# A change to a kernel

A Trainium2 kernel in raw Bass. Each change is traced through the code before it is run; then its result is given, and at the end why.

## The inputs

The reference program's inputs, by name, type and shape:

~~~text
x: float32 [64, 64, 256]
cond_64: float32 [64, 64]
fside_16xSxS_0: float32 [16, 64, 64]
mask_BxS_bf1: bool [64, 64]
mask_BxS_bk0: bool [64, 64]
L0_cond_g_norm: float32 [256]
L0_cond_Wq: float32 [256, 1024]
L0_cond_Wkv: float32 [256, 128]
L0_cond_q_scale: float32 [64]
L0_cond_k_scale: float32 [64]
L0_cond_null_attn_bias: float32 [16]
L0_cond_w0: float32 [1, 256]
L0_cond_b0: float32 [256]
L0_cond_g0: float32 [256]
L0_cond_w1: float32 [256, 256]
L0_cond_b1: float32 [256]
L0_cond_g1: float32 [256]
L0_cond_w2: float32 [256, 16]
L0_cond_b2: float32 [16]
L0_cond_Wout: float32 [1024, 256]
L0_cond_g_out: float32 [256]
L0_ffn_W_fc: float32 [1024, 256]
L0_ffn_W_proj: float32 [256, 1024]
L1_cond_g_in: float32 [256]
L1_cond_null_attn_bias: float32 [16]
L1_cond_Wq: float32 [256, 1024]
L1_cond_Wkv: float32 [256, 128]
L1_cond_Wo: float32 [1024, 256]
L1_cond_g_out: float32 [256]
L1_ffn_g1: float32 [256]
L1_ffn_g2: float32 [256]
L1_ffn_Wq: float32 [256, 256]
L1_ffn_Wkc: float32 [64, 256]
L1_ffn_Wvc: float32 [64, 256]
L1_ffn_Wo: float32 [256, 256]
L1_ffn_Wr: float32 [8, 256]
L1_ffn_expert_bias: float32 [8]
L1_ffn_sW1: float32 [256, 256]
L1_ffn_sW2: float32 [256, 256]
L1_ffn_sW3: float32 [256, 256]
L1_ffn_eW1: float32 [8, 256, 256]
L1_ffn_eW2: float32 [8, 256, 256]
L1_ffn_eW3: float32 [8, 256, 256]
~~~

## The kernel

This version passes the check below. Parts that the changes do not touch are left out, as marked.

~~~python
from contextlib import ExitStack
import concourse.bass as bass
import numpy as np
from concourse import mybir
F32 = mybir.dt.float32
F32R = mybir.dt.float32r
BF16 = mybir.dt.bfloat16
U8 = mybir.dt.uint8
I32 = mybir.dt.int32
ALU = mybir.AluOpType
ACT = mybir.ActivationFunctionType
AX = mybir.AxisListType
P = 128
SEQS, S, D = 64, 64, 256
TILES = SEQS * S // P
KD = D // P
H, DH = 16, 64
INNER = H * DH
CH = INNER // P
KVN = 2 * DH + H
# ... lines 21 to 30 left out
QBANKS = CH // 2
PAIRS = TILES // G2
HB = 4
CB = HB * DH // P
# ... lines 35 to 49 left out
    one, mem, n = np.float32(1.0), np.float32(0.0), 0
# ... lines 51 to 55 left out
def least_with(n):
    low, high = np.float32(0.0).view(np.int32), np.float32(2.0).view(np.int32)
    while high - low > 1:
        mid = (low + high) // 2
        low, high = (low, mid) if spikes(np.int32(mid).view(np.float32)) >= n else (mid, high)
# ... lines 61 to 67 stand in the diff
        eng.wait_ge(sem, n)
def spread(t, par):
    return 32 * (t - par) + 64
def v_there(done, t):
    return 64 * ((done + t) // VV + 1)
def live(t):
    return not isinstance(t, int) or 0 <= t < TILES
# ... lines 75 to 114 left out
def build(nc, a, out):
    ctx = ExitStack()
    with ctx:
        base = -(-nc.sbuf_base // 64) * 64
        place = {}
        def region(name, nbytes, at=None):
# ... lines 121 to 125 left out
        def sb(where, name, shape, dt):
            n = int(np.prod(shape[1:])) * (1 if dt == U8 else 2 if dt == BF16 else 4)
            at, end = place[where]
            place[where][0] = at + -(-n // 32) * 32
            assert place[where][0] <= end, (where, name, place[where][0] - end)
            return nc.alloc_sbuf_tensor_at(name, shape, dt, offset=at)
        K = 1024
# ... lines 133 to 135 left out
        region("const", 12 * K)
        work = region("work", 41 * K)
# ... lines 138 to 141 left out
        region("ffn_work", 41 * K, at=work)
        region("blk_w", 32 * K, at=ffw)
        region("xf_all", 41 * K, at=work)
        assert attw == work + 41 * K
# ... lines 146 to 148 left out
        def sem(name):
            if name not in sems:
                sems[name] = ctx.enter_context(nc.semaphore(name))
            return sems[name]
# ... lines 153 to 157 left out
        psS = ctx.enter_context(nc.psum_tensor("psS", [P, 2, 512], F32))
        psT = ctx.enter_context(nc.psum_tensor("psT", [P, 2, 512], F32))
        psW = ctx.enter_context(nc.psum_tensor("psW", [P, 512], F32))
        psM = ctx.enter_context(nc.psum_tensor("psM", [P, 512], F32))
        ident = sb("const", "ident", [P, P], F32)
        rms_eps = sb("const", "rms_eps", [P, 1], F32)
        ln_eps = sb("const", "ln_eps", [P, 1], F32)
        mhalf = sb("const", "mhalf", [P, 32], F32)
        route_at = place["const"][0]
        mask_w = sb("const", "mask_w", [P, TILES, S // 4], I32)
        negmask = sb("const", "negmask", [P, TILES, S], BF16)
        assert place["const"][0] >= route_at + 6 * K
# ... lines 170 to 175 stand in the diff
        nvcol = sb("const", "nvcol", [P, 1], F32)
        nbias = sb("const", "nbias", [P, H], F32)
        ksc = sb("const", "ksc", [P, 1], F32)
        qsc = sb("const", "qsc", [P, 1], F32)
        ksrow = sb("const", "ksrow", [P, DH], F32)
        qsrow = sb("const", "qsrow", [P, DH], F32)
        tiny = sb("const", "tiny", [P, 8], F32)
        wq = [sb("attw", f"wq{i}", [P, KD, INNER], F32R) for i in range(2)]
        wkvn = [sb("attw", f"wkvn{i}", [P, KD, KVN], F32R) for i in range(2)]
        wout = [sb("attw", f"wout{i}", [P, CH, D], F32R) for i in range(2)]
        st6 = sb("const", "st6", [P, 6], F32)
        mv = [sb("const", f"mv{i}", [P, 2], F32) for i in range(2)]
        vareps = sb("const", "vareps", [P, 1], F32)
        rstd = [sb("const", f"rstd{i}", [P, 1], F32) for i in range(2)]
        kvs = sb("work", "kvs", [P, 2 * DH], F32)
        junk = sb("work", "junk", [P, DH], F32)
        kss = sb("work", "kss", [P, 1], F32)
        kmx = sb("work", "kmx", [P, 1], F32)
        qss = sb("work", "qss", [P, G2, H], F32)
        qmx = [sb("work", f"qmx{i}", [P, G2, H], F32) for i in range(2)]
# ... lines 196 to 202 stand in the diff
        vv = [sb("work", f"vv{i}", [P, 2, DH], F32) for i in range(VV)]
        kT = sb("work", "kT", [P, P], F32)
        m16 = sb("work", "m16", [P, H], F32)
        ex = [sb("work", f"ex{i}", [P, H, S + 1], F32) for i in range(2)]
        den = sb("work", "den", [P, H], F32)
        rden = sb("work", "rden", [P, H], F32)
        pn = sb("work", "pn", [P, H, S], F32)
        pT = sb("work", "pT", [P, CH, P], F32)
        oT = [sb("work", f"oT{i}", [P, CH, P], F32R) for i in range(2)]
        sqT = [sb("work", f"sqT{i}", [P, 2, QT], F32) for i in range(2)]
# ... lines 213 to 215 left out
        qT = [sb(f"qT{i}", f"qT{i}", [P, CH, QT], F32) for i in range(2)]
        xT = [[sb("xT", f"xT{i}{j}", [P, KD, QT], F32R) for j in range(2)] for i in range(2)]
        SS = 512 - G2 * CH
        wfc = [sb("ffw", f"wfc{i}", [P, KD, FF], F32R) for i in range(2)]
        wpr = [sb("ffw", f"wpr{i}", [P, FC, D], F32R) for i in range(2)]
        gout0 = sb("const", "gout0", [P, KD], F32)
# ... lines 222 to 229 left out
        up_bank = (psW[:], psM[:])
        y_bank = (psQ, psS)
# ... lines 232 to 240 left out
        g2col = sb("const", "g2col", [P, KD], F32)
        ebias = sb("const", "ebias", [P, E], F32)
# ... lines 243 to 277 left out
        logits = sb("const", "logits", [P, TILES, E], F32)
        iota8 = sb("const", "iota8", [P, E], F32)
        before_f = sb("const", "before_f", [P, P], F32)
        before = sb("const", "before", [P, P], BF16)
        ones = sb("const", "ones", [P, P], BF16)
        top_w = [sb("const", f"top_w{i}", [P, TILES], F32) for i in range(TOP_K)]
        slots = sb("const", "slots", [1, ROUTED], I32)
# ... lines 285 to 312 left out
        source = sb("const", "source", [P, ROUTED + 8], I32)
        target = sb("const", "target", [P, ROUTED], I32)
# ... lines 315 to 319 left out
        both = [nc.alloc_sbuf_tensor_at(f"both{i}", [P, G4, TOP_K, D], F32, offset=w_at + 24 * K + 8 * K * i) for i in range(GROUPS)]
# ... lines 321 to 324 left out
        lo_kvn = attw + 4 * KD * (2 * INNER + KVN)
        lo_o = attw + 4 * KD * 2 * (INNER + KVN) + 4 * CH * D
        raw_q = nc.alloc_sbuf_tensor_at("raw_q", [P, KD, INNER], F32, offset=lo_q)
        raw_kvn = nc.alloc_sbuf_tensor_at("raw_kvn", [P, KD, KVN], F32, offset=lo_kvn)
        raw_o = nc.alloc_sbuf_tensor_at("raw_o", [P, CH, D], F32, offset=lo_o)
# ... lines 330 to 337 left out
        r_w2 = sb("relpos", "r_w2", [P, KD, H], F32)
        r_rows = {n: sb("relpos", f"r_{n}", [P, D], F32) for n in ("w0", "b0", "g0", "b1", "g1")}
        r_b2 = sb("relpos", "r_b2", [H, 1], F32)
# ... lines 341 to 346 left out
        r_out = sb("relpos", "r_out", [H, P], F32)
        wn_tmp = sb("relpos", "wn_tmp", [P, H, DH], F32)
        rel_dram = nc.dram_tensor("rel_bias", (H, S, P), F32, kind="Internal").ap()
        x_dram = a["x"].rearrange("(t p) d -> p t d", p=P)
        out_dram = out.rearrange("(t p) d -> p t d", p=P)
        LAYERS = (
            dict(n="a", done=0, cosine=True, mask="mask0", g="g_norm", wq="Wq0", wkv="Wkv0", wo="Wout0", nb="nb0"),
            dict(n="c", done=TILES, cosine=False, mask="mask1", g="g_in", wq="Wq1", wkv="Wkv1", wo="Wo1", nb="nb1"),
        )
        LOADED = {"a": 16 * 18, "c": 16 * 12}
        COUNTS = dict(loaded=LOADED["a"], braw=48, causal=2, nk=6 + KD, wn=KD, whi=2 * KD + 1,
                     wlo=2 * KD + 1, mask=1)
        def nth(L, name, n):
            return n + COUNTS[name] if L["done"] else n
        def x_bank(t):
            return psT[:, t, 0:D] if t < 2 else psM[:, 0:D]
        def swapped(v):
# ... lines 364 to 366 left out
        def _(sp):
            def load_layer(L):
                ld = sem("l_loaded")
                sp.dma_start(gcol[:], a[L["g"]].rearrange("(k p) -> p k", p=P), allow_slow_non_contiguous=True).then_inc(ld, 16)
                sp.dma_start(nkb[:], a["null"][0:1, :].to_broadcast([P, DH])).then_inc(ld, 16)
                sp.dma_start(nvb[:], a["null"][1:2, :].to_broadcast([P, DH])).then_inc(ld, 16)
                for half in range(2):
                    sp.dma_start(nvcol[half * DH:(half + 1) * DH, :], a["null"][1:2, :].rearrange("o d -> d o"),
                                 allow_slow_non_contiguous=True).then_inc(ld, 16)
                for b in range(2):
                    sp.dma_start(nbias[b * S:(b + 1) * S, :], a[L["nb"]][b:b + 1, :].to_broadcast([S, H])).then_inc(ld, 16)
                for b in range(2):
                    sp.dma_start(mask_w[b * S:(b + 1) * S, :, :], a[L["mask"]].rearrange("(t b) j -> b t j", b=2)[b:b + 1]
                                 .to_broadcast([S, TILES, S // 4])).then_inc(ld, 16)
                sp.dma_start(raw_q[:], a[L["wq"]].rearrange("(k p) n -> p k n", p=P)).then_inc(ld, 16)
                sp.dma_start(raw_kvn[:, :, 0:2 * DH], a[L["wkv"]].rearrange("(k p) n -> p k n", p=P)).then_inc(ld, 16)
                sp.dma_start(raw_o[:], a[L["wo"]].rearrange("(k p) n -> p k n", p=P)).then_inc(ld, 16)
            def load_ffn(t):
                if t == 2:
                    sp.dma_start(gout0[:], a["g_out0"].rearrange("(k p) -> p k", p=P), allow_slow_non_contiguous=True).then_inc(sem("f_loaded"), 16)
                    sp.dma_start(raw_pr[:], a["Wproj"].rearrange("(k p) n -> p k n", p=P)).then_inc(sem("f_loaded"), 16)
# ... lines 388 to 390 left out
            def load_block(t):
# ... lines 392 to 394 left out
                ld = sem("d_loaded")
                for col, name in ((g1col, "g1"), (g2col, "g2")):
                    sp.dma_start(col[:], a[name].rearrange("(k p) -> p k", p=P), allow_slow_non_contiguous=True).then_inc(ld, 16)
                sp.dma_start(gout1[:], a["g_out1"].rearrange("(o d) -> o d", o=1).to_broadcast([P, D])).then_inc(ld, 16)
                sp.dma_start(ebias[:], a["ebias"].rearrange("(o e) -> o e", o=1).to_broadcast([P, E])).then_inc(ld, 16)
                sp.dma_start(raw_bqkv[:], a["Wqkv"].rearrange("(k p) n -> p k n", p=P)).then_inc(ld, 16)
                sp.dma_start(raw_bwo[:], a["Wo"].rearrange("(k p) n -> p k n", p=P)).then_inc(ld, 16)
                sp.dma_start(bwr[:], a["Wr"].rearrange("(k p) n -> p k n", p=P)).then_inc(ld, 16)
# ... lines 403 to 414 left out
            for half in range(2):
                for row, name in ((ksc, "k_scale"), (qsc, "q_scale")):
                    sp.dma_start(row[half * DH:(half + 1) * DH, :], a[name].rearrange("(d o) -> d o", o=1),
                                 allow_slow_non_contiguous=True).then_inc(sem("l_loaded"), 16)
            for row, name in ((ksrow, "k_scale"), (qsrow, "q_scale")):
                sp.dma_start(row[:], a[name].rearrange("(o d) -> o d", o=1).to_broadcast([P, DH])).then_inc(sem("l_loaded"), 16)
            for name, key in (("w0", "rw0"), ("b0", "rb0"), ("g0", "rg0"), ("b1", "rb1"), ("g1", "rg1")):
                sp.dma_start(r_rows[name][:], a[key].rearrange("(o d) -> o d", o=1).to_broadcast([P, D])).then_inc(sem("rel_loaded"), 16)
# ... lines 423 to 427 left out
            sp.dma_start(rel_dram, r_out[:].unsqueeze(1).to_broadcast([H, S, P])).then_inc(sem("rel_stored"), 16)
            sp.wait_ge(sem("rel_stored"), 16)
            sp.dma_start(bias_t[0:S, :, :], bass.AP(rel_dram.tensor, S - 1, [[P - 1, S], [S * P, H], [1, S]])).then_inc(sem("l_braw"), 16)
            for half in range(2):
                sp.dma_start(swapped(bias_t)[:, :, half, :],
                             bass.AP(rel_dram.tensor, (1 - half) * S * P + S - 1, [[P - 1, S], [2 * S * P, CH], [1, S]])).then_inc(sem("l_braw"), 16)
            spread_v(LAYERS[0], load_ffn)
            sp.wait_ge(sem("const_pool"), CONSTANTS)
# ... lines 436 to 442 stand in the diff
                             a["fside"].rearrange("(c a) i j -> a i c j", a=2)[1 - half]).then_inc(sem("l_braw"), 16)
            spread_v(LAYERS[1], load_block)
            def load_expert(p, slot, done):
                w13 = raw_w[:, slot, 1, 0:2 * KD * D].rearrange("p (k w n) -> p k w n", k=KD, w=2)
# ... lines 447 to 491 left out
        def _(pool):
# ... lines 493 to 496 left out
            nc.gpsimd.memset(rms_eps[:], 1e-6).then_inc(c, 1)
            nc.gpsimd.iota(r_pos[:], pattern=[[0, 1]], base=S - 1, channel_multiplier=-1,
                           allow_small_or_imprecise_dtypes=True).then_inc(c, 1)
            nc.gpsimd.memset(before_f[:], 1.0).then_inc(c, 1)
# ... lines 501 to 510 stand in the diff
                                    pattern=[[-1, P]], channel_multiplier=1).then_inc(c, 1)
            def norm_root(done, t):
                if live(t):
                    pool.wait_ge(sem("t_mv"), done + t + 1)
# ... lines 515 to 528 left out
            def causal(L):
                pool.wait_ge(sem("l_braw"), nth(L, "braw", 48))
                pool.wait_ge(sem("t_rstd"), L["done"] + 4 + 1)
                if L["cosine"]:
                    pool.wait_ge(sem("t_rk"), 1)
                else:
                    pool.wait_ge(sem("f_lo"), FC * GROUPS)
                for half in range(2):
                    v = bias_t[half * S:(half + 1) * S, :, :]
                    nc.gpsimd.affine_select(out=v, in_=v, compare_op=ALU.is_ge, fill=NEG, base=0,
                                            pattern=[[0, H], [-1, S]], channel_multiplier=1).then_inc(sem("l_causal"), 1)
                pool.wait_ge(sem("l_causal"), nth(L, "causal", 2))
            rel_rstd(0)
            def attention(L, between):
                done = L["done"]
                def step(i):
                    t = i - 3
                    if live(t):
                        pool.wait_ge(sem("t_rden"), done + t + 1)
                        reach(pool, sem("t_pTp"), done + t)
# ... lines 549 to 557 stand in the diff
                                                ALU.add).then_inc(sem("t_bm"), 1)
                    t = i
                    if live(t) and L["cosine"]:
                        pool.wait_ge(sem("t_kmx"), t + 1)
# ... lines 562 to 565 left out
                    if live(t) and L["cosine"]:
                        g = t // G2
                        pool.wait_ge(sem("t_qmx"), g + 1)
                        reach(pool, sem("t_snr"), t - 1)
                        nc.gpsimd.tensor_tensor(rq[t % 2][:], qmx[g % 2][:, t % G2, :], mhalf[:, 0:H], ALU.pow).then_inc(sem("t_rq"), 1)
# ... lines 571 to 579 left out
            def ffn_norm(g):
                pool.wait_ge(sem("f_mv"), G4 * g + G4)
                nc.gpsimd.tensor_tensor(fve[:], fmv[:, :, 1], ln_eps[:].to_broadcast([P, G4]), ALU.add).then_inc(sem("f_ve"), 1)
# ... lines 583 to 609 left out
            def block_step(i, par):
                other = (par + 1) % 2
                t = i - 4
                if live(t):
                    pool.wait_ge(sem("t_rden"), BLK + t + 1)
                    reach(pool, sem("t_pTp"), BLK + t)
                    nc.gpsimd.tensor_tensor(bpn[:], be[:], brd[:].unsqueeze(2).to_broadcast([P, HB, S]), ALU.mult).then_inc(sem("t_pn"), 1)
# ... lines 617 to 661 left out
            nc.gpsimd.tensor_tensor(hot_number[:], hot_tile[:], number[:].unsqueeze(2).to_broadcast([P, TOP_K * TILES, ROUTED]),
# ... lines 663 to 678 left out
        def _(act):
            def split_hi(L):
                n = L["n"]
                act.wait_ge(sem("l_loaded"), nth(L, "loaded", LOADED[n]))
                act.wait_ge(sem("l_wn"), nth(L, "wn", KD))
                for k in range(KD):
                    nc.scalar.activation(wkvn[0][:, k, :], raw_kvn[:, k, :], ACT.Copy, scale=gcol[:, k:k + 1]).then_inc(sem("l_whi"), 1)
            def split_q_hi(k):
                nc.scalar.activation(wq[0][:, k, :], raw_q[:, k, :], ACT.Copy, scale=gcol[:, k:k + 1]).then_inc(sem("l_whi"), 1)
            def split_out_hi():
                nc.scalar.activation(wout[0][:], raw_o[:], ACT.Copy).then_inc(sem("l_whi"), 1)
# ... lines 690 to 692 left out
            def rel_transposed(k):
                act.wait_ge(sem("rel_Tp"), k + 1)
                nc.scalar.activation(r_hT[:], psW[:, 0:D], ACT.Copy).then_inc(sem("rel_T"), 1)
            def attention(L, between):
                done = L["done"]
                first_bank = QBANKS * PAIRS * (done // TILES)
                def query_bank(i, cc):
# ... lines 700 to 705 left out
                    ins = nc.scalar.activation(qT[g % 2][:, 2 * n:2 * n + 2, :].rearrange("p c q -> p (c q)"), psQ[:, cc, :], ACT.Copy)
                    if L["cosine"]:
# ... lines 708 to 710 left out
                def step(i):
                    t = i - 1
                    if live(t):
                        act.wait_ge(sem("t_kTp"), done + t + 1)
                        reach(act, sem("t_sp"), done + t)
                        nc.scalar.activation(kT[:], psM[:, 0:P], ACT.Copy, scale=ksc[:, 0:1]).then_inc(sem("t_kT"), 1)
                        if L["cosine"] and t % G2 == 0:
                            act.wait_ge(sem("t_ssm"), i + 1)
                            reach(act, sem("t_qmx"), t // G2)
                            for half, bank in enumerate((psM, psW)):
                                ins = nc.scalar.activation(qss[:].rearrange("p j (c a) -> p j c a", a=2)[:, :, :, half],
                                                           bank[:, SS:512].rearrange("p (j c) -> p j c", c=CH), ACT.Copy)
                            ins.then_inc(sem("t_ssev"), 1)
                    t = i - LATE
                    if live(t):
                        act.wait_ge(sem("t_pTp"), done + t + 1)
                        reach(act, sem("t_pv"), done + t)
                        nc.scalar.activation(pT[:], psT[:].rearrange("p a (c q) -> p (a c) q", q=P), ACT.Copy).then_inc(sem("t_pT"), 1)
# ... lines 729 to 738 stand in the diff
                            nc.scalar.activation(kn[:], psM[:, 0:DH].unsqueeze(1).to_broadcast([P, 2, DH]), ACT.Copy).then_inc(sem("t_kn"), 1)
                        reach(act, sem("t_vp"), done + t)
                        nc.scalar.activation(kvs[:], psM[:, 0:2 * DH], ACT.Copy).then_inc(sem("t_kvs"), 1)
                        if L["cosine"]:
# ... lines 743 to 747 left out
                    if live(t):
                        reach(act, sem("t_wo"), done + t)
                        act.wait_ge(sem("t_pv"), done + t + 1)
                        for b in range(2):
                            nc.scalar.activation(oT[0][:, :, b * S:b * S + S], psS[:, b, :].rearrange("p (c q) -> p c q", q=S),
# ... lines 753 to 760 left out
                    if live(t) and L["cosine"]:
                        act.wait_ge(sem("t_rk"), t + 1)
                        reach(act, sem("t_kTp"), t)
                        nc.scalar.activation(kn[:], kvs[:, 0:DH].unsqueeze(1).to_broadcast([P, 2, DH]), ACT.Copy,
                                             scale=rk[:, 0:1]).then_inc(sem("t_kn"), 1)
                    t = i - LATE
                    if live(t):
                        act.wait_ge(sem("t_wo"), done + t + 1)
                        nc.scalar.activation(O[:, t, :], psW[:, 0:D], ACT.Copy).then_inc(sem("t_oev"), 1)
# ... lines 770 to 773 left out
            def norm_hi(done, t):
                if live(t):
                    g, j = t // G2, t % G2
                    act.wait_ge(sem("t_xTp"), done + t + 1)
                    nc.scalar.activation(xT[g % 2][0][:, :, j * P:j * P + P], x_bank(t).rearrange("p (k q) -> p k q", q=P),
                                         ACT.Copy).then_inc(sem("t_xhi"), 1)
# ... lines 780 to 786 left out
            def second_layer(i):
                if i == -4:
                    rel_silu(1)
                elif i == -3:
                    rel_transposed(1)
                    act.wait_ge(sem("rel_mm"), 2)
                    nc.scalar.activation(r_out[:], psW[0:H, 0:P], ACT.Identity, bias=r_b2[:, 0:1]).then_inc(sem("rel_out"), 1)
                    split_out_hi()
                elif i == TILES - 2:
                    act.wait_ge(sem("f_loaded"), 32)
                    nc.scalar.activation(wpr[0][:], raw_pr[:], ACT.Copy).then_inc(sem("f_whi"), 1)
                elif i == TILES:
                    act.wait_ge(sem("f_loaded"), 48)
                    for k in range(KD):
                        nc.scalar.activation(wfc[0][:, k, :], raw_fc[:, k, :], ACT.Copy, scale=gout0[:, k:k + 1]).then_inc(sem("f_whi"), 1)
# ... lines 802 to 804 left out
            def ffn_in_hi(g, par):
                act.wait_ge(sem("f_cTp"), g + 1)
                reach(act, sem("f_up"), FC * (g - 1))
                nc.scalar.activation(cT[par][0][:], psT[:], ACT.Copy).then_inc(sem("f_chi"), 1)
# ... lines 809 to 812 left out
            def ffn_hi(s, par):
# ... lines 814 to 817 left out
                nc.scalar.activation(hT[par][0][:], hf[par][:], ACT.Copy).then_inc(sem("f_hi"), 1)
            def ffn_out(g, par):
                act.wait_ge(sem("f_dn"), FC * g + FC)
                nc.scalar.activation(cur[:].rearrange("p (a n) -> p a n", a=2), y_bank[par][:], ACT.Copy).then_inc(sem("f_y"), 1)
# ... lines 822 to 844 left out
            def block_weights(i):
                if i == TILES:
                    act.wait_ge(sem("d_loaded"), 16 * 7)
                    for k in range(KD):
                        nc.scalar.activation(bqkv[0][:, k, :], raw_bqkv[:, k, :], ACT.Copy, scale=g1col[:, k:k + 1]).then_inc(sem("d_whi"), 1)
                    nc.scalar.activation(bwo[0][:], raw_bwo[:], ACT.Copy).then_inc(sem("d_whi"), 1)
            attention(LAYERS[1], block_weights)
            act.wait_ge(sem("t_oev"), 2 * TILES)
            def block_step(i, par):
                t = i + 2
                if live(t):
# ... lines 856 to 858 left out
                    nc.scalar.activation(sqj[0][:], O[:, t, :], ACT.Square, scale=float(D) ** -0.5, accum_out=ss1[par][:]).then_inc(sem("d_ss1"), 1)
                t = i - 5
                if live(t):
                    act.wait_ge(sem("t_pv"), BLK + t + 1)
                    reach(act, sem("t_wo"), BLK + t)
                    nc.scalar.activation(boT[0][:], psM[:, 0:D].rearrange("p (k q) -> p k q", q=P), ACT.Copy).then_inc(sem("t_ohi"), 1)
                t = i - 4
                if live(t):
                    act.wait_ge(sem("t_pTp"), BLK + t + 1)
                    reach(act, sem("t_pv"), BLK + t)
                    nc.scalar.activation(bpT[:], psT[:, 1, 0:D].rearrange("p (k q) -> p k q", q=P), ACT.Copy).then_inc(sem("t_pT"), 1)
                t = i - 9
                if live(t):
                    act.wait_ge(sem("d_xfTp"), t + 1)
                    reach(act, sem("d_lgp"), t)
                    nc.scalar.activation(xff[:], psQ[:, 0, D:2 * D].rearrange("p (k q) -> p k q", q=P), ACT.Copy).then_inc(sem("d_xff"), 1)
                t = i - 9
                if live(t):
                    nc.scalar.activation(xf_all[:, t, :], xf[:], ACT.Copy).then_inc(sem("d_xfa"), 1)
# ... lines 878 to 882 left out
                if live(t):
                    act.wait_ge(sem("t_qTp"), t + 1)
                    reach(act, sem("t_sp"), BLK + t)
                    nc.scalar.activation(bqT[:], psT[:, 0, 0:D].rearrange("p (k q) -> p k q", q=P), ACT.Copy).then_inc(sem("t_qT"), 1)
                    nc.scalar.activation(bkT[:], psT[:, 0, D:D + P], ACT.Copy, scale=float(DH) ** -0.5).then_inc(sem("t_kT"), 1)
                t = i - 1
                if live(t):
                    act.wait_ge(sem("t_qp"), 2 * BLK + t + 1)
                    reach(act, sem("t_qTp"), t)
                    nc.scalar.activation(bq[:], psQ[:, 1, 0:D], ACT.Copy).then_inc(sem("t_qn"), 1)
                    nc.scalar.activation(bk[:], psQ[:, 1, D:D + DH].unsqueeze(1).to_broadcast([P, 2, DH]), ACT.Copy).then_inc(sem("t_kn"), 1)
                    nc.scalar.activation(v_all[:, t, :], psQ[:, 1, D + DH:QKV], ACT.Copy).then_inc(sem("t_vp"), 1)
                t = i
                if live(t):
                    act.wait_ge(sem("t_xTp"), BLK + t + 1)
                    reach(act, sem("t_qp"), 2 * BLK + t)
                    nc.scalar.activation(nxT[0][:], psQ[:, 0, 0:D].rearrange("p (k q) -> p k q", q=P), ACT.Copy).then_inc(sem("t_xhi"), 1)
                t = i - 6
                if live(t):
# ... lines 902 to 904 left out
                    nc.scalar.activation(sqj[1][:], O[:, t, :], ACT.Square, scale=float(D) ** -0.5, accum_out=ss2[par][:]).then_inc(sem("d_ss2"), 1)
            pipeline(act, block_step, 4, 10)
            def split_expert(n, part):
# ... lines 908 to 915 left out
                nc.scalar.activation(W[:, slot, 0, third], raw_w[:, slot, 1, third], ACT.Copy,
                                     scale=g2col[:, part:part + 1] if part < KD else 1.0).then_inc(sem("e_whi"), 1)
            def expert_step(i, m, shared=None):
# ... lines 919 to 925 left out
                if kind(t, shared):
                    act.wait_ge(sem("e_xTp"), t + 1)
                    reach(act, sem("e_up"), t - 1)
                    nc.scalar.activation(exT[par][0][:], psM[:, 0:D].rearrange("p (k q) -> p k q", q=P), ACT.Copy).then_inc(sem("e_xhi"), 1)
                t = i - 4
                if kind(t, shared) == "routed":
                    act.wait_ge(sem("e_dn"), t + 1)
                    reach(act, sem(f"e_stored{m}"), stored(t - FIRST, m))
                    nc.scalar.activation(result[m][:], psW[:, 0:D], ACT.Copy).then_inc(sem("e_out"), 1)
                t = i - 3
                if kind(t, shared):
                    act.wait_ge(sem("e_hTp"), t + 1)
                    reach(act, sem("e_dn"), t)
                    nc.scalar.activation(ehT[0][:], psT[:, 0, 0:D].rearrange("p (k q) -> p k q", q=P), ACT.Copy).then_inc(sem("e_hhi"), 1)
# ... lines 940 to 947 left out
            def first_half(i):
                if i in (1, 2):
                    act.wait_ge(sem("r_hot"), 1)
                    k = slice((i - 1) * TILES, i * TILES)
                    nc.scalar.activation(hot_part[:, k, :], hot_tile[:, k, :], ACT.Copy, scale=iota_part[:, 0:1]).then_inc(sem("r_hots"), 1)
# ... lines 953 to 968 left out
        def _(dve):
            def null_key(L):
                n = L["n"]
                dve.wait_ge(sem("l_loaded"), nth(L, "loaded", LOADED[n]))
                nk = sem("l_nk")
                if L["cosine"]:
# ... lines 975 to 991 left out
                for k in range(KD):
# ... lines 993 to 995 left out
                    nc.vector.tensor_tensor(prod, raw_q[:, k, :].rearrange("p (h d) -> p h d", h=H),
                                            nkb[:].unsqueeze(1).to_broadcast([P, H, DH]), ALU.mult).then_inc(nk, 1)
                    dve.wait_ge(nk, nth(L, "nk", (7 if L["cosine"] else 2) + k))
                    nc.vector.tensor_reduce(raw_kvn[:, k, 2 * DH:KVN], prod, AX.X, ALU.add).then_inc(sem("l_wn"), 1)
# ... lines 1000 to 1013 left out
            def masks(L):
                nc.vector.tensor_scalar(negmask[:], mask_w[:].bitcast(U8), -1.0, -NEG, ALU.add, ALU.mult).then_inc(sem("l_mask"), 1)
# ... lines 1016 to 1024 left out
            def attention(L, start, between):
                done = L["done"]
                def step(i):
# ... lines 1028 to 1033 left out
                    if live(t):
                        dve.wait_ge(sem("t_sp"), done + t + 1)
                        reach(dve, sem("t_pn"), done + t - 1)
                        e = ex[t % 2]
                        by_slot = lambda v: v.rearrange("p (c a) j -> p c a j", a=2)
                        scores = psS[:].rearrange("p a (c j) -> p c a j", j=S)
# ... lines 1040 to 1056 stand in the diff
                        dve.wait_ge(sem("t_null"), done + t + 1)
                        nc.vector.tensor_reduce(m16[:], e[:], AX.X, ALU.max).then_inc(sem("t_m0"), 1)
                        dve.wait_ge(sem("t_m0"), done + t + 1)
                        nc.vector.tensor_tensor(e[:], e[:], m16[:].unsqueeze(2).to_broadcast([P, H, S + 1]),
                                                ALU.subtract).then_inc(sem("t_sub"), 1)
                    t = i
                    if live(t):
                        if L["cosine"]:
# ... lines 1065 to 1072 left out
                    if live(t) and L["cosine"] and t % G2 == 0:
# ... lines 1074 to 1083 left out
                    if live(t):
                        for b in range(2):
                            dve.wait_ge(sem("t_ohi"), 2 * (done + t) + b + 1)
                            nc.vector.scalar_tensor_tensor(oT[1][:, :, b * S:b * S + S], psS[:, b, :].rearrange("p (c q) -> p c q", q=S),
# ... lines 1088 to 1101 left out
            dve.wait_ge(sem("const_pool"), CONSTANTS)
# ... lines 1103 to 1147 left out
            def second_layer(i):
                if i == -4:
                    dve.wait_ge(sem("rel_mm"), 1)
                    nc.vector.tensor_tensor(r_h[:], psS[:, 0, 0:D], r_rows["b1"][:], ALU.add).then_inc(sem("rel_chain"), 2)
# ... lines 1152 to 1262 left out
            def block_step(i, par):
# ... lines 1264 to 1292 left out
                if live(t):
                    dve.wait_ge(sem("t_sp"), BLK + t + 1)
                    scores = psS[:, :, 0:CB * S].rearrange("p a (c j) -> p c a j", j=S)
                    nc.vector.tensor_reduce(bm[:].rearrange("p (c a) -> p c a", a=2), scores, AX.X, ALU.max).then_inc(sem("t_m0"), 1)
# ... lines 1297 to 1341 left out
            def route():
# ... lines 1343 to 1346 left out
                dve.wait_ge(sem("const_pool"), CONSTANTS + 6)
# ... lines 1348 to 1405 left out
                nc.vector.tensor_tensor(hot_tile[:], iota_tile[:].unsqueeze(1).to_broadcast([P, TOP_K * TILES, ROUTED]),
                                        pos_tile[:].unsqueeze(2).to_broadcast([P, TOP_K * TILES, ROUTED]), ALU.is_equal).then_inc(sem("r_hot"), 1)
                then(nc.vector.scalar_tensor_tensor(pos_row[:], pos_tile[:], -float(P), places, ALU.mult, ALU.add))
                return ends
            def one_hot_rows(c):
                n = TOP_K * TILES // 4
                q = slice(c * n, c * n + n)
                nc.vector.tensor_tensor(hot_row[:, q, :], iota_row[:].unsqueeze(1).to_broadcast([P, n, P]),
                                        pos_row[:, q].unsqueeze(2).to_broadcast([P, n, P]), ALU.is_equal).then_inc(sem("r_hots"), 1)
# ... lines 1415 to 1496 left out
        def _(pe):
            def attention(L, between):
# ... lines 1499 to 1516 left out
                def query_squares(i):
# ... lines 1518 to 1522 left out
                    for cc in range(2):
                        for h in range(2):
                            for j in range(G2):
                                for half in range(2):
                                    for b in range(2):
                                        at = SS + j * CH + 2 * (n + cc) + h
                                        f = slice(half * DH, half * DH + DH)
                                        mm = nc.tensor.matmul((psM, psW)[half][b * S:b * S + S, at:at + 1],
                                                              sqT[cc][f, h, j * P + b * S:j * P + b * S + S], ind[f, half:half + 1],
                                                              start=True, stop=True, skip_group_check=True)
                    mm.then_inc(sem("t_ssm"), 1)
                def step(i):
                    reach(pe, sem("t_xlo"), done + min(i + 3, TILES))
                    reach(pe, sem("t_kvs"), done + min(i, TILES))
                    if L["cosine"]:
                        query_squares(i)
                    t = i - 1
                    if live(t):
                        pe.wait_ge(sem("t_kn"), done + t + 1)
                        nc.tensor.transpose(psM[:, 0:P], kn[:].rearrange("p a d -> p (a d)"), ident[:]).then_inc(sem("t_kTp"), 1)
                    t = i - LATE
                    if live(t):
                        pe.wait_ge(sem("t_pn"), done + t + 1)
                        reach(pe, sem("t_pT"), done + t)
                        for c in range(CH):
# ... lines 1548 to 1551 left out
                    if live(t):
                        g, at = t // G2, slice(t % G2 * P, t % G2 * P + P)
                        reach(pe, sem("t_kT"), done + t)
                        if L["cosine"]:
                            reach(pe, sem("t_ssev"), (i + 1) // G2)
                        for k in range(KD):
                            for j, (u, w) in enumerate(PASSES):
                                mm = nc.tensor.matmul(psM[:, 0:KVN], xT[g % 2][u][:, k, at], wkvn[w][:, k, :],
# ... lines 1560 to 1563 left out
                    if live(t):
                        pe.wait_ge(sem("t_pT"), done + t + 1)
                        pe.wait_ge(sem(f"t_vv{t % VV}"), v_there(done, t))
                        reach(pe, sem("t_left"), done + min(i - 1, TILES))
                        for b in range(2):
                            for half in range(2):
                                f = slice(half * S, half * S + S)
                                slot = slice((half ^ b) * S, (half ^ b) * S + S)
                                mm = nc.tensor.matmul(psS[f, b, :], vv[t % VV][slot, b, :], pT[slot, :, b * S:b * S + S],
                                                      start=True, stop=True, skip_group_check=True)
# ... lines 1574 to 1579 left out
                    if live(t):
# ... lines 1581 to 1584 left out
                        for u in range(2):
                            if u:
                                pe.wait_ge(sem("t_olo"), 2 * (done + t) + 2)
                            for c in range(CH):
                                for w in range(2 - u):
                                    mm = nc.tensor.matmul(psW[:, 0:D], oT[u][:, c, :], wout[w][:, c, :],
                                                          start=(u == 0 and c == 0 and w == 0), stop=(u == 1 and c == CH - 1))
                        mm.then_inc(sem("t_wo"), 1)
                    t = i - 1
                    if live(t):
                        g, at = t // G2, t % G2 * P
                        reach(pe, sem("t_olo"), 2 * (done + i - LATE + 1) if i >= LATE else 0)
# ... lines 1597 to 1609 stand in the diff
                    if between:
                        between(i)
            pe.wait_ge(sem("const_pool"), CONSTANTS)
            def rel_layer(k):
# ... lines 1614 to 1618 left out
                if k == 0:
                    for c in range(KD):
                        mm = nc.tensor.matmul(psS[:, 0, 0:D], r_hT[:, c, :], r_w1[:, c, :], start=(c == 0), stop=(c == KD - 1))
                    mm.then_inc(sem("rel_mm"), 1)
                else:
                    for c in range(KD):
                        mm = nc.tensor.matmul(psW[0:H, 0:P], r_w2[:, c, :], r_hT[:, c, :], start=(c == 0), stop=(c == KD - 1))
# ... lines 1626 to 1654 left out
            def ffn_down(g, par, f):
# ... lines 1656 to 1659 left out
                for t in range(G4):
                    for j, (u, w) in enumerate(PASSES):
                        mm = nc.tensor.matmul(y_bank[par][:, t // 2, t % 2 * D:t % 2 * D + D], hT[f % 2][u][:, t * P:t * P + P], wpr[w][:, f, :],
                                              start=(f == 0 and j == 0 and t % 2 == 0), stop=(f == FC - 1 and j == 2),
                                              skip_group_check=True)
# ... lines 1665 to 1887 left out
~~~

## The check

Each version is built for the chip and then run in the instruction-level simulator with its race detector on. The run must end, and the outputs must be finite and agree with the reference within bounds. A version can fail by a data race, a semaphore race, a deadlock, NaN or inf, wrong values, a read of memory that it has not written, or a refusal by the build. The simulator fills memory that was never written with NaN and refuses most reads of bytes that still belong to an earlier tile. The race detector takes semaphore waits and drains, with what follows from them, as order. Queue order serves between TensorE's matmuls and transposes, except in the row-tile case below; on another engine it does not order a compute instruction's write after an earlier compute instruction's read, whatever the distance. It also counts as data races, when nothing orders them, two engines on one PSUM bank and 32-partition quadrant, reads included; two matmuls from different row tiles of one tiling mode into one bank and quadrant; and two Pool instructions in which different Q7 cores both read or both write the same 16 partitions, the cores being counted from each operand's start partition. A wait on an engine's compute instruction covers its earlier compute instructions. Most reads of SBUF or PSUM bytes last written under another tensor's name are refused, padding included.

## Change 1, to the kernel above

~~~diff
--- before.py
+++ after.py
@@ -61,7 +61,8 @@
     return float(np.int32(high).view(np.float32))
 LEVELS = [least_with(n + 1) for n in range(LIF_STEPS)]
 BLK = 2 * TILES
-CONSTANTS = 13
+CONSTANTS = 16
+SN = 4
 PASSES = ((0, 0), (0, 1), (1, 0))
 def reach(eng, sem, n):
     if not isinstance(n, int) or n > 0:
@@ -170,6 +171,7 @@
         bias_t = sb("bias", "bias_t", [P, H, S], F32)
         masked = sb("work", "masked_bias", [P, H, S], F32)
         ind = sb("const", "ind", [P, 2], F32)
+        pick = sb("const", "pick", [P, S], BF16)
         gcol = sb("const", "gcol", [P, KD], F32)
         nkb = sb("const", "nkb", [P, DH], F32)
         nvb = sb("const", "nvb", [P, DH], F32)
@@ -196,7 +198,7 @@
         rq = [sb("work", f"rq{i}", [P, H], F32) for i in range(2)]
         rk = sb("work", "rk", [P, 1], F32)
         kn = sb("work", "kn", [P, 2, DH], F32)
-        sn = [sb("work", f"sn{i}", [P, H], F32) for i in range(2)]
+        sn = [sb("work", f"sn{i}", [P, H], F32) for i in range(SN)]
         region("more", 2 * K, at=place["stage"][0] + 16 * K)
         vp = [sb("more", f"vp{i}", [P, DH], F32) for i in range(VP)]
         xn = sb("more", "xn", [P, D], F32)
@@ -436,7 +438,7 @@
             sp.dma_start(xf_dram[0:1, :], blank[:]).then_inc(sem("xf_stored"), 16)
             sp.wait_ge(sem("t_oev"), TILES)
             load_layer(LAYERS[1])
-            sp.wait_ge(sem("t_bm"), TILES)
+            sp.wait_ge(sem("t_sum"), TILES)
             sp.dma_start(bias_t[0:S, :, :], a["fside"].rearrange("h i j -> i h j")).then_inc(sem("l_braw"), 16)
             for half in range(2):
                 sp.dma_start(swapped(bias_t)[:, :, half, :],
@@ -501,10 +503,13 @@
             nc.gpsimd.memset(ones[:], 1.0).then_inc(c, 1)
             nc.gpsimd.memset(blank[:], 0.0).then_inc(c, 1)
             nc.gpsimd.memset(ind[:], 0.0).then_inc(c, 1)
-            pool.wait_ge(c, 9)
+            nc.gpsimd.memset(pick[:], 0.0).then_inc(c, 1)
+            pool.wait_ge(c, 10)
             for half in range(2):
                 nc.gpsimd.memset(ind[half * DH:(half + 1) * DH, half:half + 1], 1.0).then_inc(c, 1)
-                pool.wait_ge(c, 10 + half)
+                pool.wait_ge(c, 11 + 2 * half)
+                nc.gpsimd.memset(pick[half * S:half * S + 1, :], 1.0).then_inc(c, 1)
+                pool.wait_ge(c, 12 + 2 * half)
             nc.gpsimd.affine_select(out=before_f[:], in_=before_f[:], compare_op=ALU.is_gt, fill=0.0, base=0,
                                     pattern=[[1, P]], channel_multiplier=-1).then_inc(c, 1)
             nc.gpsimd.affine_select(out=ident[:], in_=ident[:], compare_op=ALU.not_equal, fill=1.0, base=0,
@@ -549,9 +554,10 @@
                         nc.gpsimd.tensor_tensor(pn[:], ex[t % 2][:, :, 0:S], rden[:].unsqueeze(2).to_broadcast([P, H, S]),
                                                 ALU.mult).then_inc(sem("t_pn"), 1)
                     t = i - 1
-                    if live(t):
+                    if t == 0:
+                        causal(L)
+                    if live(t) and not L["cosine"]:
                         if t == 0:
-                            causal(L)
                             pool.wait_ge(sem("l_mask"), nth(L, "mask", 1))
                         reach(pool, sem("t_sum"), done + t)
                         nc.gpsimd.tensor_tensor(masked[:], bias_t[:], negmask[:, t:t + 1, :].to_broadcast([P, H, S]),
@@ -729,10 +735,10 @@
                     t = i
                     if live(t):
                         act.wait_ge(sem("t_kvp"), done + t + 1)
-                        reach(act, sem("t_null"), done + t - 1)
-                        nc.scalar.activation(sn[t % 2][0:S, :], psM[0:S, 2 * DH:KVN], ACT.Copy)
+                        reach(act, sem("t_null"), done + t - SN + 1)
+                        nc.scalar.activation(sn[t % SN][0:S, :], psM[0:S, 2 * DH:KVN], ACT.Copy)
                         for half in range(2):
-                            nc.scalar.activation(sn[t % 2][S:P, :].rearrange("p (c a) -> p c a", a=2)[:, :, half],
+                            nc.scalar.activation(sn[t % SN][S:P, :].rearrange("p (c a) -> p c a", a=2)[:, :, half],
                                                  psM[S:P, 2 * DH:KVN].rearrange("p (c a) -> p c a", a=2)[:, :, 1 - half], ACT.Copy)
                         if not L["cosine"]:
                             reach(act, sem("t_kTp"), done + t)
@@ -1040,17 +1046,18 @@
                         if L["cosine"]:
                             dve.wait_ge(sem("t_rq"), t + 1)
                             scale = rq[t % 2][:].rearrange("p (c a) -> p c a", a=2).unsqueeze(3).to_broadcast([P, CH, 2, S])
-                            nc.vector.tensor_tensor(by_slot(e[:, :, 0:S]), scores, scale, ALU.mult).then_inc(sem("t_left"), 1)
-                            nc.vector.tensor_tensor(e[:, :, S], sn[t % 2][:], rq[t % 2][:], ALU.mult).then_inc(sem("t_snr"), 1)
-                            dve.wait_ge(sem("t_bm"), t + 1)
-                            dve.wait_ge(sem("t_left"), t + 1)
-                            nc.vector.tensor_tensor(e[:, :, 0:S], e[:, :, 0:S], masked[:], ALU.add).then_inc(sem("t_sum"), 1)
+                            nc.vector.tensor_tensor(e[:, :, S], sn[t % SN][:], rq[t % 2][:], ALU.mult).then_inc(sem("t_snr"), 1)
                             dve.wait_ge(sem("t_snr"), t + 1)
                             nc.vector.tensor_tensor(e[:, :, S], e[:, :, S], nbias[:], ALU.add).then_inc(sem("t_null"), 1)
+                            nc.vector.tensor_tensor(by_slot(e[:, :, 0:S]), scores, scale, ALU.mult).then_inc(sem("t_left"), 1)
+                            if t == 0:
+                                dve.wait_ge(sem("l_causal"), 2)
+                            dve.wait_ge(sem("t_left"), t + 1)
+                            nc.vector.tensor_tensor(e[:, :, 0:S], e[:, :, 0:S], bias_t[:], ALU.add).then_inc(sem("t_sum"), 1)
                         else:
-                            dve.wait_ge(sem("t_bm"), done + t + 1)
+                            dve.wait_ge(sem("t_bm"), t + 1)
                             nc.vector.tensor_tensor(by_slot(e[:, :, 0:S]), scores, by_slot(masked[:]), ALU.add).then_inc(sem("t_left"), 1)
-                            nc.vector.tensor_tensor(e[:, :, S], sn[t % 2][:], nbias[:], ALU.add).then_inc(sem("t_null"), 1)
+                            nc.vector.tensor_tensor(e[:, :, S], sn[t % SN][:], nbias[:], ALU.add).then_inc(sem("t_null"), 1)
                             dve.wait_ge(sem("t_left"), done + t + 1)
                             dve.sem_inc(sem("t_sum"), 1)
                         dve.wait_ge(sem("t_sum"), done + t + 1)
@@ -1597,13 +1604,22 @@
                         reach(pe, sem("t_left"), done + t)
                         pe.wait_ge(sem("t_kT"), done + t + 1)
                         apart(pe, (sem("t_qev"), first_bank + QBANKS * (g + 1)))
+                        if L["cosine"]:
+                            if t == 0:
+                                pe.wait_ge(sem("l_mask"), 1)
+                            for a in range(2):
+                                for b in range(2):
+                                    q = slice(b * S, b * S + S)
+                                    nc.tensor.matmul(psS[q, a, :].rearrange("p (c j) -> p c j", j=S), pick[q, :],
+                                                     negmask[q, t:t + 1, :].to_broadcast([S, CH, S]),
+                                                     start=True, stop=False, skip_group_check=True)
                         for c in range(CH):
                             for half in range(2):
                                 for b in range(2):
                                     f = slice(half * DH, half * DH + DH)
                                     q = slice(b * S, b * S + S)
                                     mm = nc.tensor.matmul(psS[q, half ^ b, c * S:c * S + S], qT[g % 2][f, c, at + b * S:at + b * S + S],
-                                                          kT[f, q], start=True, stop=True, skip_group_check=True)
+                                                          kT[f, q], start=not L["cosine"], stop=True, skip_group_check=True)
                         mm.then_inc(sem("t_sp"), 1)
                 for i in range(-1, TILES + LATE):
                     step(i)
~~~

### Trace

1. Hunks in order.
- Constants: `CONSTANTS` 13→16, new `SN = 4`.
- New `pick`, [P, 64] bf16 in const (128 bytes).
- `sn` goes from 2 to 4 slots in work (64 bytes each).
- SP: the reload of `bias_t` waits on `t_sum` instead of `t_bm`.
- Pool setup: a memset of `pick` to zero and two one-row memsets, with shifted waits on `const_pool` (c).
- Pool attention: `causal(L)` stays at t == 0; the `masked` add and the `l_mask` wait now run only in layer c.
- ACT: the `sn` guard is `t_null` ≥ done+t-SN+1, with slot t % SN.
- DVE: the null column comes first in the cosine layer; `bias_t` is added instead of `masked`; the `l_causal` wait is at t == 0; layer c waits on `t_bm` ≥ t+1.
- PE: four mask matmuls per cosine tile into `psS` banks 0 and 1, start=True; the score matmuls use start=False there.

2. Constant count. Zeroing `pick` makes ten increments, as `pool.wait_ge(c, 10)` expects. Half 0: `ind` makes 11 (wait 11), `pick` row 0 makes 12 (wait 12). Half 1: 13 and 14, waits `11 + 2` and `12 + 2`. Two affine selects bring 16 = `CONSTANTS`. The old sum was 9+2+2 = 13, consistent. PE executes `pe.wait_ge(sem("const_pool"), CONSTANTS)` before its work, so `pick` is written under its own name before any read. The wait at 10 orders the zeroing before the row writes.

3. Space. `pick` adds 128 bytes and `sn` adds 128 bytes. The regions' totals cannot be formed, because several `sb` lines are left out; the growth is small.

4. SP move. In layer a the last reader of `bias_t` is now the DVE add that increments `t_sum`. Is 64 = `TILES` reached only after all 64 reads? There is one increment per tile, at the add itself, so the reload follows tile 63's read. Layer c cannot raise it earlier, because its tiles come later on DVE.

5. `t_bm`. Layer a makes no increments now. Layer c makes one per tile, and DVE waits for t+1: 1 at t=0, 64 at t=63. Pool's `reach(pool, sem("t_sum"), done + t)` guards the overwrite of `masked`; at t=0 it asks 64, which layer a supplies. Other uses of `t_bm` in omitted lines, if any, cannot be judged.

6. Removed wait. In layer a `t_bm` carried both causal and mask readiness to DVE. Causal: `dve.wait_ge(sem("l_causal"), 2)` at t == 0 precedes the first read of `bias_t`. Mask: PE waits `l_mask` ≥ 1 before reading `negmask`. Could PE's wait deadlock? In the former order DVE had to issue `masks` before its t == 0 wait on `t_bm`. No mask instruction stands between the printed `t_sp` wait and that point except in the omitted query-free stretch, which prints only views. So `masks` was issued before DVE blocks on `t_sp`, and PE is released. The rewrite of `negmask` for layer c must follow PE's reads; its call site is left out, so that stays unjudged.

7. `sn` slots. Tile 4 writes slot 0 and needs `t_null` ≥ 1, which follows DVE's read of slot 0 for tile 0 (the cosine `t_null` waits on `t_snr`; layer c's is attached to the read). At tile 64 (done=64, t=0) slot 0 was last used by tile 60, and the guard asks 61. That holds. In layer a, tile 63 asks 60 for tile 59, the same slot 3. Also correct.

8. DVE chain. The product writes `e[:, :, 0:S]` and `t_left` ≥ t+1 precedes the in-place add. The null product and its add are separated by `t_snr`. Then `t_sum` and `t_null` are awaited before the max. Arithmetic: (mask + qk)·rq + bias keeps a masked entry strongly negative for a positive rq; NEG itself is not printed.

9. Mask matmul operands. `pick[q, :]` has 64 rows and 64 columns, bf16; the moving side is 64 rows × 8·64 = 512 columns, bf16 through a zero-step dim; the output is 512 fp32, one bank. Only row 0 of each half of `pick` is one, so each output row gets `negmask` of partition 64b, and both halves hold their sequence's mask on all partitions through the broadcast load. The value is right.

10. Accumulation bits. The matmul for (a, b) has start=True over bank a, partitions 64b to 64b+63, and sets all 512 columns. Other (a, b) pairs touch other bank × quadrant groups. So start=False scores find their bits set and add, if the mask matmul has written first. Is that order present?

11. Row tiles for tile t=0, by hand. A matmul's row tile comes from its operands' start partition, its column tile from the output's.
- Mask, `for a ... for b`: rows come from `q`, so row tile 64b, output bank a, partitions from 64b. (0,0): row 0; (0,1): row 64; (1,0): row 0, bank 1, partitions 0-63; (1,1): row 64, bank 1, partitions 64-127.
- Scores: `qT[g % 2][f, ...]`, `kT[f, q]` with `f` from 64·half, output `psS[q, half ^ b, ...]`. half 0, b 0: row 0, bank 0, partitions 0-63. half 0, b 1: row 0, bank 1, partitions 64-127. half 1, b 0: row 64, bank 1, partitions 0-63. half 1, b 1: row 64, bank 0, partitions 64-127.

12. Comparison per bank and half. Bank 0: mask row 0 with scores row 0 at partitions 0-63, and row 64 with row 64 at partitions 64-127; these match. Bank 1, partitions 64-127: mask row 64, score row 0. Bank 1, partitions 0-63: mask row 0, score row 64. Both are 64×64 tiles, so one tiling mode and different row tiles into the same bank and quadrants. The bytes also overlap, and the score accumulates on the mask's write.

13. Does anything order them? Between the mask loop and `for c in range(CH)` there is no wait; the mask matmuls carry no increment at all. The `apart(pe, ...)` call stands before the mask loop, so it cannot cover it. The Trainium skill's PSUM page states that two TensorE writes from different row tiles into one bank × quadrant collide, with software left to synchronise them. The check likewise excludes queue order across row tiles. The second score matmul (c=0, half 0, b 1) follows mask (1,1) by two instructions on the queue, with no dependency.

14. Former pattern: scores write bank a, half b only from row tile a^b; the value matmul writes `psS[f, b, :]` from rows `half ^ b`, the same relation. The new mask matmuls break it for a = 1. For the next tile `reach(pe, sem("t_left"), done + t)` separates old scores from new masks, so the fault lies inside each cosine tile, from tile 0 to tile 63.

15. Weighing. Counts, slots and the moved waits hold on the printed lines. The certain fault is the unordered pair of bank-1 writes by mask and score matmuls from row tiles 0 and 64, met at the first cosine tile on any schedule. The forecast is a data race reported on `psS` bank 1; values would otherwise come out right.

Verdict before the run: it fails with a data race (chance of passing: 5 in 100).

### Result

The version failed with a data race.

~~~text
PsumBankConflict: PSUM bank conflict (core 0): PE WRITE(psS) and the earlier PE WRITE(psS) both use PSUM bank 3, partitions 64-95, and nothing orders them: the earlier instruction is PE instruction #171 and engine PE is only synchronized with PE instructions through #141. PSUM collision: two Tensor Engine matmuls from different row tiles (stationary operands at SBUF partitions 64 and 0, tiling mode 64x64) write the same PSUM bank quadrant (partitions 64-127 and 64-127) without ordering. The PE array runs different row tiles of one tiling mode concurrently; on trn2 this is NRT error 1004 (PSUM_COLLISION) at 4 or more fp32 columns per matmul and silently wrong sums at 1-2 columns.
Prior Instruction I-11184 :  PE Matmult out=[dt.float32@psS_set+66048:[[1024, 64], [1, 512]]] in=[dt.bfloat16@negmask_56_set+131072:[[2048, 64], [0, 8], [1, 64]], dt.bfloat16@pick_60_set+4096:[[64, 64], [1, 64]]] start_tensor_calc=True stop_tensor_calc=False tile_size=(64, 64) tile_position=(64, 64) 
Current Instruction I-11186 :  PE Matmult out=[dt.float32@psS_set+66048:[[1024, 64], [1, 64]]] in=[dt.float32@kT_107_set+64:[[128, 64], [1, 64]], dt.float32@qT0_119_set+64:[[2048, 64], [1, 64]]] start_tensor_calc=False stop_tensor_calc=True tile_size=(64, 64) tile_position=(0, 64) 
~~~

## Trying a fix

Steps 12 and 13 found it: I-11184 is mask matmul (1,1) at `tile_position=(64, 64)`, I-11186 the score matmul half 0, b 1 at (0, 64), both in PSUM bank 3. The repair here supplies completion order; no semaphore is free, so `t_bm`, idle in layer a, carries it.

~~~diff
--- before.py
+++ after.py
@@ -1056,5 +1056,5 @@
                             nc.vector.tensor_tensor(e[:, :, 0:S], e[:, :, 0:S], bias_t[:], ALU.add).then_inc(sem("t_sum"), 1)
                         else:
-                            dve.wait_ge(sem("t_bm"), t + 1)
+                            dve.wait_ge(sem("t_bm"), done + t + 1)
                             nc.vector.tensor_tensor(by_slot(e[:, :, 0:S]), scores, by_slot(masked[:]), ALU.add).then_inc(sem("t_left"), 1)
                             nc.vector.tensor_tensor(e[:, :, S], sn[t % SN][:], nbias[:], ALU.add).then_inc(sem("t_null"), 1)
@@ -1611,7 +1611,9 @@
                                 for b in range(2):
                                     q = slice(b * S, b * S + S)
-                                    nc.tensor.matmul(psS[q, a, :].rearrange("p (c j) -> p c j", j=S), pick[q, :],
-                                                     negmask[q, t:t + 1, :].to_broadcast([S, CH, S]),
-                                                     start=True, stop=False, skip_group_check=True)
+                                    mm = nc.tensor.matmul(psS[q, a, :].rearrange("p (c j) -> p c j", j=S), pick[q, :],
+                                                          negmask[q, t:t + 1, :].to_broadcast([S, CH, S]),
+                                                          start=True, stop=False, skip_group_check=True)
+                            mm.then_inc(sem("t_bm"), 1)
+                            pe.wait_ge(sem("t_bm"), t + 1)
                         for c in range(CH):
                             for half in range(2):
~~~

The increment sits on mask matmul (1,1), so the wait for t+1 covers all four mask matmuls before any score. Layer a brings `t_bm` to 64, hence `done + t + 1` on DVE in layer c. Pool's first increment there waits for `t_sum` at 64, which follows every PE increment and wait, so the counts do not mix. What remains is the left-out uses of `t_bm`, the space totals and the call site that rewrites `negmask`; each is likely sound. Chance of passing: 85 in 100.

The patched version passed the check.

The patch cures the fault: mask (1,1) now completes before any score, and the one wait covers the mirrored pair too. It gives up the overlap of masks and scores, also in bank 0, whose row tiles agree. The patched version was not run on a chip. `TILES` is 32, so "brings `t_bm` to 64" and "`t_sum` at 64" should read 32. "no semaphore is free" rests on no printed line, and left-out uses of `t_bm` were guessed at.

## Why change 1 failed

The deciding rule is that different row tiles of one tiling mode may not write one bank and quadrant unordered, whatever the queue order. It comes from the Trainium skill's PSUM page and the check. Before the change the scores and the value matmuls wrote `psS` here. Both wrote each bank and partition half from the same row tile, with waits between them: the scores from row tile `half` into bank `half ^ b`, the value matmuls from row tile `half ^ b` into bank `b`. The skill puts the error at 4 or more columns, and the matmuls here write 512 and 64 columns, so a run on a chip would be exposed to it too (not run).

The trace in hindsight. The forecast was right, and steps 11 to 13 decided it. Several numbers in the trace are false: `TILES = SEQS * S // P` is 64 · 64 / 128 = 32, not the 64 of steps 4, 5, 7 and 14. The `t_sum` count ends layer a at 32, layer c starts at done = 32, where the `sn` guard asks 29 for tile 28, and the last cosine tile is 31. The conclusions of these steps stand, that of step 7 because 32 is also a multiple of `SN`. In the patched version layer a raises `t_bm` again, now from PE, so step 5's wait for t+1 no longer applies and DVE asks `done + t + 1`.

Step 6 wrongly speaks of an omitted stretch: every line between DVE's `t_sp` wait and its former `t_bm` wait is printed, so its inference that `masks` is issued before the `t_sp` wait holds. Only the rewrite of `negmask` for layer c rests on left-out lines. Step 2 infers the tenth increment partly from the wait, and step 8 assumes the sign of `rq` and the size of NEG. The pass of the patched version speaks for the constant count, the space, the `sn` slots and the `t_sum` reload in the simulator.

To carry over. When a matmul is added into a PSUM bank that other matmuls write, for instance to pre-fill it, compare the tiling modes and the start partitions of both stationary operands for every bank and quadrant, because TensorE queue order does not order different row tiles of one tiling mode; where the mode is one and the start partitions differ, place both on one row tile or wait on the first matmul's completion.
